# A change to a kernel

A Trainium2 kernel in Tile for eight cores. Each change is traced through the code before it is run; then its result is given, and at the end why.

## The inputs

From the reference program:

~~~python
kernel_name = 'mk_adaln_ffn_d1_seqx_r4_ca6032'
~~~

The reference program's inputs, by name, type and shape, before any split over the cores:

~~~text
x: bfloat16 [8, 512, 256]
cond_256: bfloat16 [8, 64]
L0_cond_q_right: bfloat16 [4, 64]
L0_cond_spectral_gate: bfloat16 [1, 1, 1, 64]
L0_ffn_W_in: bfloat16 [256, 256]
L0_ffn_b_in: bfloat16 [256]
L0_ffn_W_gate: bfloat16 [256, 8]
L0_ffn_b_gate: bfloat16 [8]
L0_ffn_W1: bfloat16 [8, 256, 1024]
L0_ffn_b1: bfloat16 [8, 1024]
L0_ffn_W2: bfloat16 [8, 1024, 256]
L0_ffn_b2: bfloat16 [8, 256]
L0_ffn_W_out: bfloat16 [256, 256]
L0_ffn_b_out: bfloat16 [256]
~~~

## The kernel

This version passes the check below. Lines that stand in the diff are not repeated here, as marked.

~~~python
import concourse.bass as bass
import concourse.tile as tile
from concourse import mybir
BF = mybir.dt.bfloat16
F16 = mybir.dt.float16
F32 = mybir.dt.float32
I32 = mybir.dt.int32
# ... lines 8 to 19 stand in the diff
    return {"x": (("core_a", "core_b", "hbm"), None, None)}
def kernel(tc, ins, outs):
    nc = tc.nc
    out = outs[0]
    ins = {k: v[:] for k, v in ins.items()}
    x = ins["x"]
    V, S, G, PE, SP = nc.vector, nc.scalar, nc.gpsimd, nc.tensor, nc.sync
    with (
        tc.sbuf_pool(name="const", bufs=1) as cp,
        tc.psum_pool(name="acc", bufs=1) as ap,
    ):
        r13 = cp.tile([13, 64], BF, name="r13")
        x_sb = cp.tile([128, 4, 256], BF, name="x_sb")
        win = cp.tile([128, 2, 256], BF, name="win")
        wgate = cp.tile([128, 2, 8], BF, name="wgate")
        rows = cp.tile([1, 520], BF, name="rows")
        binb = cp.tile([128, 256], BF, name="binb")
        b1 = cp.tile([8, 1024], BF, name="b1")
        b2 = cp.tile([8, 256], BF, name="b2")
        wout = cp.tile([128, 2, 256], BF, name="wout")
        SP.dma_start(out=r13[0:8], in_=ins["cond_256"])
        S.dma_start(out=r13[8:12], in_=ins["L0_cond_q_right"])
        SP.dma_start(out=r13[12:13], in_=ins["L0_cond_spectral_gate"].rearrange("a b c d -> (a b c) d"))
        SP.dma_start(out=x_sb[:], in_=x[0].rearrange("(i p) d -> p i d", p=128))
        S.dma_start(out=win[:], in_=ins["L0_ffn_W_in"].rearrange("(k p) c -> p k c", p=128))
        S.dma_start(out=wgate[:], in_=ins["L0_ffn_W_gate"].rearrange("(k p) c -> p k c", p=128))
        S.dma_start(out=rows[:, 0:256], in_=ins["L0_ffn_b_in"].unsqueeze(0))
        S.dma_start(out=rows[:, 256:264], in_=ins["L0_ffn_b_gate"].unsqueeze(0))
        SP.dma_start(out=binb[:], in_=ins["L0_ffn_b_in"].unsqueeze(0).to_broadcast([128, 256]))
        S.dma_start(out=b1[:], in_=ins["L0_ffn_b1"])
        S.dma_start(out=b2[:], in_=ins["L0_ffn_b2"])
        S.dma_start(out=wout[:], in_=ins["L0_ffn_W_out"].rearrange("(k p) c -> p k c", p=128))
        S.dma_start(out=rows[:, 264:520], in_=ins["L0_ffn_b_out"].unsqueeze(0))
        W1 = cp.tile([128, 8 * 2048], BF, name="w1")
        W2 = cp.tile([128, 8 * 2048], BF, name="w2")
        sm = cp.tile([13, 45], BF, name="sm")
        G.memset(sm[:], 0.0)
        for base, row0, table in ((0, 0, LSEL), (16, 8, RSEL)):
            for k, st, step, n, sign in table:
                v = sm[:, base + st : base + st + step * (n - 1) + 1 : step]
                G.affine_select(out=v, in_=v, pattern=[[0, n]], compare_op=ALU.not_equal, fill=float(sign), base=-(row0 + k), channel_multiplier=1)
        G.affine_select(out=sm[:, 32:45], in_=sm[:, 32:45], pattern=[[-1, 13]], compare_op=ALU.not_equal, fill=1.0, base=1, channel_multiplier=1)
        G.affine_select(out=sm[:, 32:33], in_=sm[:, 32:33], pattern=[[0, 1]], compare_op=ALU.not_equal, fill=1.0, base=-12, channel_multiplier=1)
        ident = cp.tile([128, 128], BF, name="ident")
        V.memset(ident[:], 0.0)
# ... lines 65 to 70 stand in the diff
        S.activation(warm[:], half[:, 0:1], ACT.Exp)
        identd = cp.tile([128, 64], BF, name="identd")
# ... lines 73 to 104 stand in the diff
            pq = ps([128, 61], F32, "b0")
            for h in range(2):
                o = pq[64 * h : 64 * h + 64]
                PE.matmul(o[:, 0:8], lhsT=r13[:], rhs=sm[:, 16:32].rearrange("p (k j h) -> p h k j", h=2, j=2)[:, h], start=True, stop=True)
                PE.matmul(o[:, 8:24], lhsT=r13[:], rhs=sm[:, 0:16], start=True, stop=True)
                PE.matmul(o[:, 24:37], lhsT=r13[:], rhs=sm[:, 32:45], start=True, stop=True)
                PE.matmul(o[:, 37:45], lhsT=r13[:], rhs=sm[:, 0:16].rearrange("p (k h j) -> p h k j", h=2, j=4)[:, h], start=True, stop=True)
                PE.matmul(o[:, 45:61], lhsT=r13[:], rhs=sm[:, 16:32], start=True, stop=True)
            cf = cp.tile([128, 61], F32, name="cf")
            V.tensor_copy(cf[:], pq[:])
            sq = cp.tile([128, 12], F32, name="sq")
            ss = cp.tile([128, 2], F32, name="ss")
            V.tensor_mul(sq[:], cf[:, 25:37], cf[:, 25:37])
            prod = cp.tile([128, 2, 2, 4, 4], F32, name="prod")
            V.tensor_mul(
                prod[:, 0],
                cf[:, 8:24].rearrange("p (i k) -> p i k", k=4).unsqueeze(1).to_broadcast([128, 2, 4, 4]),
                cf[:, 0:8].rearrange("p (k j) -> p j k", j=2).unsqueeze(2).to_broadcast([128, 2, 4, 4]),
            )
            V.reduce_sum(ss[:, 0:1], sq[:, 0:8], axis=AX.X)
            V.reduce_sum(ss[:, 1:2], sq[:, 8:12], axis=AX.X)
            V.tensor_mul(
                prod[:, 1],
                cf[:, 37:45].rearrange("p (i k) -> p i k", k=4).unsqueeze(2).to_broadcast([128, 2, 4, 4]),
                cf[:, 45:61].rearrange("p (k j) -> p j k", j=4).unsqueeze(1).to_broadcast([128, 2, 4, 4]),
            )
            V.tensor_scalar_add(ss[:], ss[:], 1e-8)
            rs = cp.tile([128, 2], F32, name="rs")
            G.tensor_tensor(out=rs[:], in0=ss[:], in1=half[:], op=ALU.pow)
            A = cp.tile([128, 16], F32, name="A")
            V.reduce_sum(A[:], prod[:].rearrange("p a b c k -> p (a b c) k"), axis=AX.X)
            scl = cp.tile([128, 1], F32, name="scl")
            V.scalar_tensor_tensor(out=scl[:], in0=rs[:, 0:1], scalar=rs[:, 1:2], in1=cf[:, 24:25], op0=ALU.mult, op1=ALU.mult)
            AA = cp.tile([128, 16], F32, name="AA")
            V.tensor_scalar_mul(AA[:], A[:], scl[:])
            winT = cp.tile([128, 2, 256], BF, name="winT")
            pt = ps([128, 512], BF, "b1")
            for c in range(2):
                for k in range(2):
                    PE.transpose(pt[:, 256 * c + 128 * k : 256 * c + 128 * k + 128], win[:, k, 128 * c : 128 * c + 128], ident[:])
            S.copy(winT[:].rearrange("p a b -> p (a b)"), pt[:])
            xT = cp.tile([128, 2, 512], BF, name="xT")
            for k in range(2):
                pt = ps([128, 512], BF, f"a{k}")
                for i in range(4):
                    PE.transpose(pt[:, 128 * i : 128 * i + 128], x_sb[:, i, 128 * k : 128 * k + 128], ident[:])
                S.copy(xT[:, k, :], pt[:])
            pg = ps([128, 4, 8], F32, "c0")
            for h in range(2):
                for j in range(4):
                    for c in range(2):
                        PE.matmul(pg[64 * h : 64 * h + 64, j, :], lhsT=winT[:, c, 64 * j : 64 * j + 64], rhs=wgate[:, c, :], start=(c == 0), stop=(c == 1))
            wg1 = cp.tile([128, 4, 8], F32, name="wg1")
            S.copy(wg1[:], pg[:])
            pbi = ps([128, 2, 128], F32, "b1")
            for c in range(2):
                PE.matmul(pbi[:, c, :], lhsT=rows[:, 128 * c : 128 * c + 128], rhs=ones[0:1, :], start=True, stop=True)
            binc = cp.tile([128, 2, 128], BF, name="binc")
            S.copy(binc[:], pbi[:])
            plb = ps([128, 8], F32, "c1")
            PE.matmul(plb[:], lhsT=ones[0:1, :], rhs=rows[:, 256:264], start=True, stop=False)
            for c in range(2):
                PE.matmul(plb[:], lhsT=binc[:, c, :], rhs=wgate[:, c, :], start=False, stop=(c == 1))
            lbias = cp.tile([128, 8], F32, name="lbias")
            S.copy(lbias[:], plb[:])
            prw = cp.tile([128, 2, 8, 4], F32, name="prw")
            V.tensor_mul(
                prw[:],
                AA[:, 0:8].rearrange("p (k j) -> p k j", j=4).unsqueeze(2).to_broadcast([128, 2, 8, 4]),
                wg1[:].rearrange("p j e -> p e j").unsqueeze(1).to_broadcast([128, 2, 8, 4]),
            )
            wlf = cp.tile([128, 2, 8], F32, name="wlf")
            V.reduce_sum(wlf[:], prw[:], axis=AX.X)
            wl = cp.tile([128, 2, 2, 8], BF, name="wl")
            V.tensor_copy(wl[:, 0], wlf[:])
            V.tensor_sub(wl[:, 1], wlf[:], wl[:, 0])
            Tb = cp.tile([128, 8, 64], BF, name="Tb")
            for n in range(8):
                if n % 2:
                    S.mul(Tb[:, n, :], identd[:], AA[:, 8 + n : 9 + n])
                else:
                    V.tensor_scalar_mul(Tb[:, n, :], identd[:], AA[:, 8 + n : 9 + n])
            Tbv = Tb[:].rearrange("p (k j) d -> p k (j d)", k=2)
            lg = ps([128, 4, 8], F32, "b0")
            for i in range(4):
                for k in range(2):
                    for q in range(2):
                        PE.matmul(lg[:, i, :], lhsT=xT[:, k, 128 * i : 128 * i + 128], rhs=wl[:, q, k, :], start=(k == 0 and q == 0), stop=(k == 1 and q == 1))
            pw = ps([128, 2, 256], F32, "c0")
            for j in range(2):
                for k in range(2):
                    PE.matmul(pw[:, j, :], lhsT=Tbv[:, k, 128 * j : 128 * j + 128], rhs=win[:, k, :], start=(k == 0), stop=(k == 1))
            weff = cp.tile([128, 2, 256], BF, name="weff")
            S.copy(weff[:], pw[:])
            lgs = cp.tile([128, 4, 8], F32, name="lgs")
            V.tensor_add(lgs[:], lg[:], lbias[:].unsqueeze(1).to_broadcast([128, 4, 8]))
            srt = cp.tile([128, 4, 8], F32, name="srt")
            for i in range(4):
# ... lines 203 to 237 stand in the diff
                for ii in range(2):
                    i = 2 * hf + ii
# ... lines 240 to 298 stand in the diff
            S.activation(ex[:], dl[:], ACT.Exp)
            G.tensor_mul(ex[:], ex[:], mask[:])
            den = cp.tile([128, 4], F32, name="den")
# ... lines 302 to 487 stand in the diff
        every = cp.tile([128, 8, 4, 256], BF, name="every")
        with tc.collective(replica_groups=[list(range(8))], shared_outs=[every[:]], sems=1) as cc:
            (recv,) = cc.sems
            inc = cc.remote_dma_broadcast_einops(
                every[:].rearrange("p r i d -> p r (i d)"), yo[:].rearrange("p i d -> p (i d)"), remote_sem=recv, repeat="R p f -> S p R f"
            )
            cc.wait_inc(recv, inc, acquire=[every[:]])
        for r in range(8):
            SP.dma_start(out=out[r].rearrange("(i p) d -> p i d", p=128), in_=every[:, r])
~~~

## The check

Each version is built for the chip and then run in the instruction-level simulator with its race detector on. The run must end, and the outputs must be finite and agree with the reference within bounds. A version can fail by a data race, a semaphore race, a deadlock, NaN or inf, wrong values, a read of memory that it has not written, or a refusal by the build. The simulator fills memory that was never written with NaN and refuses most reads of bytes that still belong to an earlier tile. Tile gives a tile its slot at its first write; tiles of one tag take their slots in the order in which the code first writes them, while other ready work may be reordered; a deadlock over slots is found when the kernel is built. The race detector takes semaphore waits and drains, with what follows from them, as order. Queue order serves between TensorE's matmuls and transposes, except in the row-tile case below; on another engine it does not order a compute instruction's write after an earlier compute instruction's read, whatever the distance. It also counts as data races, when nothing orders them, two engines on one PSUM bank and 32-partition quadrant, reads included; two matmuls from different row tiles of one tiling mode into one bank and quadrant; and two Pool instructions in which different Q7 cores both read or both write the same 16 partitions, the cores being counted from each operand's start partition. A wait on an engine's compute instruction covers its earlier compute instructions. Most reads of SBUF or PSUM bytes last written under another tensor's name are refused, padding included.

## Change 1, to the kernel above

~~~diff
--- before.py
+++ after.py
@@ -8,12 +8,9 @@
 ALU = mybir.AluOpType
 ACT = mybir.ActivationFunctionType
 AX = mybir.AxisListType
-BLK = 64
-NB = 23
-NBP = NB + 1
-NSLOT = NBP * BLK
-NG = NSLOT // 128
-AT = 3
+NG = 8
+CAP = 512
+NROT = 4
 LSEL = [(0, 0, 5, 4, 1), (1, 4, 10, 2, 1), (1, 1, 10, 2, -1), (2, 7, 1, 2, 1), (2, 2, 11, 2, -1), (3, 9, 3, 2, 1), (3, 3, 3, 2, -1)]
 RSEL = [(0, 0, 5, 4, 1), (1, 1, 13, 2, 1), (1, 4, 7, 2, -1), (2, 2, 5, 2, 1), (2, 8, 5, 2, -1), (3, 3, 6, 2, 1), (3, 6, 6, 2, -1)]
 def input_shard_spec():
@@ -65,6 +62,8 @@
         G.affine_select(out=ident[:], in_=ident[:], pattern=[[-1, 128]], compare_op=ALU.not_equal, fill=1.0, base=0, channel_multiplier=1)
         ones = cp.tile([128, 128], BF, name="ones")
         V.memset(ones[:], 1.0)
+        zeros = cp.tile([1, 512], BF, name="zeros")
+        V.memset(zeros[:], 0.0)
         half = cp.tile([128, 2], F32, name="half")
         V.memset(half[:], -0.5)
         warm = cp.tile([128, 1], F32, name="warm")
@@ -73,32 +72,14 @@
         V.tensor_add(identd[:], ident[:, 0:64], ident[:, 64:128])
         tri = cp.tile([128, 128], BF, name="tri")
         G.affine_select(out=tri[:], in_=ones[:], pattern=[[1, 128]], compare_op=ALU.is_gt, fill=0.0, base=0, channel_multiplier=-1)
-        trii = cp.tile([8, 8], BF, name="trii")
-        G.affine_select(out=trii[:], in_=ones[0:8, 0:8], pattern=[[1, 8]], compare_op=ALU.is_ge, fill=0.0, base=0, channel_multiplier=-1)
-        tri64 = cp.tile([8, 8], BF, name="tri64")
-        V.tensor_scalar_mul(tri64[:], tri[0:8, 0:8], float(BLK))
-        thr = cp.tile([8, 7], F32, name="thr")
-        G.iota(thr[:], pattern=[[BLK, 7]], base=BLK, channel_multiplier=0, allow_small_or_imprecise_dtypes=True)
-        iob = cp.tile([8, NBP], F32, name="iob")
-        G.iota(iob[:], pattern=[[1, NBP]], base=0, channel_multiplier=0, allow_small_or_imprecise_dtypes=True)
-        thb = cp.tile([128, NBP], F32, name="thb")
-        G.iota(thb[:], pattern=[[BLK, NBP]], base=BLK, channel_multiplier=0, allow_small_or_imprecise_dtypes=True)
-        ios0 = cp.tile([128, BLK], F16, name="ios0")
-        G.iota(ios0[:], pattern=[[1, BLK]], base=1, channel_multiplier=0, allow_small_or_imprecise_dtypes=True)
-        rw = cp.tile([128, 4, NBP, 2], BF, name="rw")
-        G.iota(rw[:, :, :, 0], pattern=[[0, 4], [0, NBP]], base=0, channel_multiplier=1, allow_small_or_imprecise_dtypes=True)
-        rt = cp.tile([128, 4, 2], BF, name="rt")
-        G.memset(rt[:], 0.0)
-        for i in range(1, 4):
-            G.memset(rt[:, i, 0:1], 128.0 * i)
+        ra = cp.tile([128, 2, 4, 2], F16, name="ra")
+        for k in range(2):
+            G.iota(ra[:, k, :, 0], pattern=[[128, 4]], base=0, channel_multiplier=1, allow_small_or_imprecise_dtypes=True)
+        ios = cp.tile([128, 1024], F16, name="ios")
+        G.iota(ios[:], pattern=[[1, 1024]], base=1, channel_multiplier=0, allow_small_or_imprecise_dtypes=True)
         iot = cp.tile([128, 512], F16, name="iot")
         G.iota(iot[:], pattern=[[1, 512]], base=0, channel_multiplier=0, allow_small_or_imprecise_dtypes=True)
-        ios = cp.tile([128, NBP, BLK], F16, name="ios")
-        G.iota(ios[:].rearrange("p a b -> p (a b)"), pattern=[[1, NSLOT]], base=1, channel_multiplier=0, allow_small_or_imprecise_dtypes=True)
         po = [ap.tile([128, 2, 256], F32, name=f"po{h}") for h in range(2)]
-        sall = cp.tile([128, NG, 4, 2, BLK], BF, name="sall")
-        s0 = sall[:, 0, :, 0, :]
-        xs = [cp.tile([128, 2, BLK], BF, name=f"xs{q}") for q in range(2)]
         with tc.psum_pool(name="ps", bufs=1) as pp:
             def ps(shape, dt, tag):
                 return pp.tile(shape, dt, name=tag, tag=tag)
@@ -203,35 +184,18 @@
                 V.max(out=srt[:, i, :], in_=lgs[:, i, :])
             mask = cp.tile([128, 4, 8], BF, name="mask")
             V.tensor_tensor(mask[:], lgs[:], srt[:, :, 1:2].to_broadcast([128, 4, 8]), op=ALU.is_ge)
-            sp0 = ps([128, 4], F32, "c1")
-            PE.matmul(sp0[:], lhsT=tri[:], rhs=mask[:, :, 0], start=True, stop=False)
-            for j in range(3):
-                PE.matmul(sp0[:, j + 1 : 4], lhsT=ones[:], rhs=mask[:, j : j + 1, 0].to_broadcast([128, 3 - j]), start=False, stop=False)
-            PE.matmul(sp0[:], lhsT=ones[0:1, :], rhs=ones[0:1, 0:4], start=False, stop=True)
             sl_ps = ps([128, 4, 8], F32, "b1")
             PE.matmul(sl_ps[:], lhsT=tri[:], rhs=mask[:], start=True, stop=False)
             for j in range(3):
                 PE.matmul(sl_ps[:, j + 1 : 4, :], lhsT=ones[:], rhs=mask[:, j : j + 1, :].to_broadcast([128, 3 - j, 8]), start=False, stop=False)
-            pc = ps([8, 1], F32, "b0")
+            PE.matmul(sl_ps[:].rearrange("p i e -> p (i e)"), lhsT=ones[0:1, :], rhs=ones[0:1, 0:32], start=False, stop=True)
+            pc = ps([128, 8], F32, "c1")
             for i in range(4):
-                PE.matmul(pc[:], lhsT=mask[:, i, :], rhs=ones[:, 0:1], start=(i == 0), stop=(i == 3))
-            sl0 = cp.tile([128, 4], F16, name="sl0")
-            V.tensor_mul(sl0[:], sp0[:], mask[:, :, 0])
-            junk = cp.tile([8, 7], F32, name="junk")
-            nbf = cp.tile([8, 1], F32, name="nbf")
-            cnt = cp.tile([8, 1], F32, name="cnt")
-            V.tensor_copy(cnt[:], pc[:])
-            V.tensor_tensor(
-                s0, ios0[:].unsqueeze(1).to_broadcast([128, 4, BLK]), sl0[:].unsqueeze(2).to_broadcast([128, 4, BLK]), op=ALU.is_equal
-            )
-            V.tensor_scalar(out=junk[:], in0=thr[:], scalar1=cnt[:], scalar2=1.0, op0=ALU.is_lt, op1=ALU.add, accum_out=nbf[:])
-            nbb = cp.tile([8, 128], BF, name="nbb")
-            V.tensor_copy(nbb[:], nbf[:].to_broadcast([8, 128]))
-            PE.matmul(sl_ps[:], lhsT=nbb[:], rhs=tri64[:].unsqueeze(1).to_broadcast([8, 4, 8]), start=False, stop=True)
-            pend = ps([1, 8], F32, "c1")
-            PE.matmul(pend[:], lhsT=nbb[:, 0:1], rhs=trii[:], start=True, stop=True)
-            pe_ = ps([8, 1], F32, "b0")
-            PE.matmul(pe_[:], lhsT=trii[:], rhs=nbb[:, 0:1], start=True, stop=True)
+                PE.matmul(pc[:], lhsT=ones[:], rhs=mask[:, i, :], start=(i == 0), stop=(i == 3))
+            icnt = cp.tile([1, 8], I32, name="icnt")
+            V.tensor_scalar_max(icnt[:], pc[0:1, :], 1.0)
+            sl = cp.tile([128, 4, 8], F32, name="sl")
+            V.tensor_mul(sl[:], sl_ps[:], mask[:])
             t_sb = cp.tile([128, 4, 256], BF, name="t_sb")
             for hf in range(2):
                 pt2 = ps([128, 2, 256], F32, f"a{hf}")
@@ -240,59 +204,31 @@
                     for k in range(2):
                         PE.matmul(pt2[:, ii, :], lhsT=xT[:, k, 128 * i : 128 * i + 128], rhs=weff[:, k, :], start=(k == 0), stop=(k == 1))
                     V.tensor_add(t_sb[:, i, :], pt2[:, ii, :], binb[:])
-            px0 = ps([128, 2, BLK], F32, "c0")
-            for h in range(2):
-                for i in range(4):
-                    PE.matmul(px0[:, h, :], lhsT=t_sb[:, i, 128 * h : 128 * h + 128], rhs=s0[:, i, :], start=(i == 0), stop=(i == 3))
-            S.copy(xs[0][:], px0[:])
-            sl = cp.tile([128, 4, 8], F32, name="sl")
-            V.scalar_tensor_tensor(out=sl[:], in0=sl_ps[:], scalar=1.0, in1=mask[:], op0=ALU.add, op1=ALU.mult)
-            base = cp.tile([8, 2], F32, name="base")
-            V.tensor_copy(base[:, 1:2], pe_[:])
-            ends = cp.tile([1, 8], F32, name="ends")
-            V.tensor_copy(ends[:], pend[:])
-            s12 = cp.tile([128, 4, 2], F32, name="s12")
-            ssum = cp.tile([128, 4], F32, name="ssum")
-            V.reduce_max(s12[:, :, 0], sl[:], axis=AX.X)
-            V.reduce_sum(ssum[:], sl[:], axis=AX.X)
-            V.tensor_sub(base[:, 0:1], base[:, 1:2], nbf[:])
-            ecmp = cp.tile([1, NBP, 7], F32, name="ecmp")
-            V.tensor_tensor(
-                ecmp[:], iob[0:1, :].unsqueeze(2).to_broadcast([1, NBP, 7]), ends[:, 0:7].unsqueeze(1).to_broadcast([1, NBP, 7]), op=ALU.is_ge
-            )
-            V.tensor_sub(s12[:, :, 1], ssum[:], s12[:, :, 0])
-            shp = [128, NBP, 4]
-            selc = cp.tile(shp, F32, name="selc")
-            seld = cp.tile(shp, F32, name="seld")
-            sel = cp.tile(shp, F16, name="sel")
-            V.tensor_tensor(selc[:], s12[:, :, 0].unsqueeze(1).to_broadcast(shp), thb[:].unsqueeze(2).to_broadcast(shp), op=ALU.is_le)
-            dsl = cp.tile([128, 4], F32, name="dsl")
-            V.tensor_sub(dsl[:], s12[:, :, 0], s12[:, :, 1])
-            eidx = cp.tile([1, NBP], F32, name="eidx")
-            V.reduce_sum(eidx[:], ecmp[:], axis=AX.X)
-            ge = cp.tile([8, NB], F32, name="ge")
-            oh = cp.tile([8, NB], BF, name="oh")
-            V.tensor_scalar(out=ge[:], in0=iob[:, 0:NB], scalar1=base[:, 0:1], scalar2=None, op0=ALU.is_ge)
-            V.tensor_mul(seld[:], selc[:], dsl[:].unsqueeze(1).to_broadcast(shp))
-            V.scalar_tensor_tensor(out=oh[:], in0=iob[:, 0:NB], scalar=base[:, 1:2], in1=ge[:], op0=ALU.is_lt, op1=ALU.mult)
-            eoff = cp.tile([1, NBP], I32, name="eoff")
-            V.tensor_scalar_mul(eoff[:], eidx[:], 2048.0)
-            V.tensor_add(sel[:], seld[:], s12[:, :, 1].unsqueeze(1).to_broadcast(shp))
-            for b in (1, 2):
-                V.tensor_tensor(
-                    sall[:, b // 2, :, b % 2, :], ios[:, b : b + 1, :].to_broadcast([128, 4, BLK]),
-                    sel[:, b, :].unsqueeze(2).to_broadcast([128, 4, BLK]), op=ALU.is_equal,
-                )
-            pb = ps([128, 10, NB], F32, "c1")
-            for t in range(8):
-                PE.matmul(pb[:, t, :], lhsT=b1[:, 128 * t : 128 * t + 128], rhs=oh[:], start=True, stop=True)
-            for c in range(2):
-                PE.matmul(pb[:, 8 + c, :], lhsT=b2[:, 128 * c : 128 * c + 128], rhs=oh[:], start=True, stop=True)
-            bblk = cp.tile([128, 10, NB], F32, name="bblk")
-            S.copy(bblk[:], pb[:])
             for i in range(4):
                 PE.matmul(po[i // 2][:, i % 2, :], lhsT=ident[:], rhs=x_sb[:, i, :], start=(i % 2 == 0), stop=False)
                 PE.matmul(po[i // 2][:, i % 2, :], lhsT=ones[0:1, :], rhs=rows[:, 264:520], start=False, stop=False)
+            pb = ps([128, 10, 8], F32, "c0")
+            for t in range(10):
+                src = b1[:, 128 * t : 128 * t + 128] if t < 8 else b2[:, 128 * t - 1024 : 128 * t - 896]
+                PE.matmul(pb[:, t, :], lhsT=src, rhs=ident[0:8, 0:8], start=True, stop=True)
+            bcol = cp.tile([128, 10, 8], F32, name="bcol")
+            S.copy(bcol[:], pb[:])
+            cnt = cp.tile([128, 8], F32, name="cnt")
+            incl = cp.tile([128, 8], F32, name="incl")
+            base = cp.tile([128, 8], F32, name="base")
+            ibase = cp.tile([1, 8], I32, name="ibase")
+            V.tensor_copy(cnt[:], pc[:])
+            V.tensor_tensor_scan(out=incl[:], data0=cnt[:], data1=cnt[:], initial=0.0, op0=ALU.add, op1=ALU.bypass)
+            V.tensor_sub(base[:], incl[:], cnt[:])
+            V.tensor_scalar_min(ibase[:], base[0:1, :], 1024.0)
+            slg = cp.tile([128, 4, 8], F32, name="slg")
+            V.tensor_mul(slg[:], mask[:], base[:].unsqueeze(1).to_broadcast([128, 4, 8]))
+            V.tensor_add(slg[:], slg[:], sl[:])
+            s12 = cp.tile([128, 2, 4], F32, name="s12")
+            ssum = cp.tile([128, 4], F32, name="ssum")
+            V.reduce_max(s12[:, 0], slg[:], axis=AX.X)
+            V.reduce_sum(ssum[:], slg[:], axis=AX.X)
+            V.tensor_sub(s12[:, 1], ssum[:], s12[:, 0])
             dl = cp.tile([128, 4, 8], F32, name="dl")
             G.tensor_sub(dl[:], lgs[:], srt[:, :, 0:1].to_broadcast([128, 4, 8]))
             ex = cp.tile([128, 4, 8], F32, name="ex")
@@ -302,186 +238,221 @@
             V.reduce_sum(den[:], ex[:], axis=AX.X)
             V.reciprocal(den[:], den[:])
             w1e = cp.tile([128, 4, 8], F32, name="w1e")
-            V.tensor_tensor(w1e[:], sl[:], s12[:, :, 0:1].to_broadcast([128, 4, 8]), op=ALU.is_equal)
+            V.tensor_tensor(w1e[:], slg[:], s12[:, 0].unsqueeze(2).to_broadcast([128, 4, 8]), op=ALU.is_equal)
             V.tensor_mul(w1e[:], w1e[:], ex[:])
             wm = cp.tile([128, 4], F32, name="wm")
             V.reduce_sum(wm[:], w1e[:], axis=AX.X)
-            w12 = cp.tile([128, 3, 4], F32, name="w12")
-            V.tensor_mul(w12[:, 0], wm[:], den[:])
-            V.tensor_scalar(out=w12[:, 1], in0=w12[:, 0], scalar1=-1.0, scalar2=1.0, op0=ALU.mult, op1=ALU.add)
-            V.tensor_sub(w12[:, 2], w12[:, 0], w12[:, 1])
-            wsel = cp.tile(shp, F32, name="wsel")
-            G.tensor_mul(wsel[:], selc[:], w12[:, 2].unsqueeze(1).to_broadcast(shp))
-            G.tensor_add(rw[:, :, :, 1].rearrange("p i b -> p b i"), wsel[:], w12[:, 1].unsqueeze(1).to_broadcast(shp))
-        mids = [cp.tile([128, 8, BLK], BF, name=f"mid{q}") for q in range(2)]
-        eo = cp.tile([128, 2, NSLOT], BF, name="eo")
+            V.tensor_mul(ra[:, 0, :, 1], wm[:], den[:])
+            V.tensor_scalar(out=ra[:, 1, :, 1], in0=ra[:, 0, :, 1], scalar1=-1.0, scalar2=1.0, op0=ALU.mult, op1=ALU.add)
+        se = [cp.tile([128, 4, CAP], BF, name=f"se{q}") for q in range(3)]
+        sab = cp.tile([128, 2, 4, 1024], BF, name="sab")
+        xs = [cp.tile([128, 2, CAP], BF, name=f"xs{q}") for q in range(2)]
+        mids = [cp.tile([128, 8, CAP], BF, name=f"mid{q}") for q in range(2)]
+        eo = cp.tile([128, 2, 1024 + CAP], BF, name="eo")
         Pm = [cp.tile([128, 512], BF, name=f"P{g}") for g in range(NG)]
         ys = [cp.tile([128, 256], BF, name=f"y{g}") for g in range(NG)]
         tkw = cp.tile([128, NG, 2], F32, name="tkw")
-        names = ["sW%d" % e for e in range(8)] + ["sC", "sS", "sX", "sMa", "sMd", "sA", "pA", "pD", "pX", "pE", "sE", "sT", "sP", "pT", "pY", "sY", "pC"]
+        names = [f"sW{j}" for j in range(16)] + ["sS", "sA", "sD", "sE0", "sE1", "pR", "pE", "sQ", "sT", "sP", "pC"]
         sem = {n: tc.alloc_semaphore(n) for n in names}
         with tc.psum_pool(name="ffn", bufs=1) as fp:
-            pma = fp.tile([128, 512], F32, name="pma")
-            pmd_ = fp.tile([128, 512], F32, name="pmd")
-            px = fp.tile([128, 2, 256], F32, name="px")
-            ptk = fp.tile([128, 2, 256], F32, name="ptk")
-            pe2 = fp.tile([128, 2, 256], F32, name="pe2")
-            py = fp.tile([128, 2, 256], F32, name="py")
-            pmd = pmd_[:, 0 : (8 - AT) * BLK].rearrange("p (t s) -> p t s", s=BLK)
+            rot = [fp.tile([128, 512], F32, name=f"rot{q}") for q in range(NROT)]
+            pe2 = [fp.tile([128, 512], F32, name=f"pe{h}") for h in range(2)]
+            prog, uses = [], []
+            def use(kind, a, t, eng):
+                prog.append(("use", len(uses)))
+                uses.append((kind, a, t, eng))
+            for h in range(2):
+                use("X", 0, h, "A")
+            for e in range(8):
+                for t in range(8):
+                    use("M", e, t, "D" if t % 2 else "A")
+                    if t >= 3:
+                        prog.append(("W", e, t - 3))
+                    if t in (4, 5) and e < 7:
+                        use("X", e + 1, t - 4, "A")
+                    if e == 2 and t == 7:
+                        use("T", 0, 0, "D")
+                for t in range(5, 8):
+                    prog.append(("W", e, t))
+            for g in range(NG):
+                use("Y", g, 0, "D" if g % 2 else "A")
+                if g >= 3:
+                    prog.append(("C", g - 3))
+            for g in range(NG - 3, NG):
+                prog.append(("C", g))
+            nth = {"A": 0, "D": 0}
+            order = []
+            for kind, a, t, eng in uses:
+                nth[eng] += 1
+                order.append((eng, nth[eng]))
+            at = {u[:3]: i for i, u in enumerate(uses)}
             done = {
-                (sem["pC"], NG): [W1, W2, eo, *xs, *mids, pma, pmd_, px, ptk, pe2, py, *po, sall, ios, sel, bblk, eoff, t_sb, wout, *ys, *Pm, iot, tkw, rw, rt],
+                (sem["pC"], NG): [W1, W2, eo, *xs, *mids, *rot, *pe2, *po, *se, sab, ios, iot, sl, s12, ra, bcol, icnt, ibase, t_sb, wout, *ys, *Pm, tkw, zeros],
             }
-            final = dict(
-                sC=8, sS=NB - 3, sX=NB - 1, sMa=NB, sMd=NB, sA=NB, pA=NB, pD=NB, pX=NB - 1, pE=NB, sE=NB,
-                sT=NG, sP=NG, pT=NG, pY=NG, sY=NG, **{f"sW{e}": 32 for e in range(8)},
-            )
+            final = dict(sS=8, sA=nth["A"], sD=nth["D"], sE0=8, sE1=8, pR=len(uses), pE=8, sQ=8, sT=1, sP=NG, **{f"sW{j}": 16 for j in range(16)})
             for n, v in final.items():
                 done[(sem[n], v)] = []
             with tc.tile_critical(name="ffn", done=done):
                 for e in range(8):
-                    sl_ = slice(2048 * e, 2048 * e + 2048)
-                    SP.dma_start(out=W1[:, sl_].rearrange("p (k c) -> p k c", k=2), in_=ins["L0_ffn_W1"][e].rearrange("(k p) c -> p k c", p=128)).then_inc(sem[f"sW{e}"], 16)
-                    SP.dma_start(out=W2[:, sl_].rearrange("p (k c) -> p k c", k=8), in_=ins["L0_ffn_W2"][e].rearrange("(k p) c -> p k c", p=128)).then_inc(sem[f"sW{e}"], 16)
+                    q = slice(2048 * e, 2048 * e + 2048)
+                    SP.dma_start(out=W1[:, q].rearrange("p (k c) -> p k c", k=2), in_=ins["L0_ffn_W1"][e].rearrange("(k p) c -> p k c", p=128)).then_inc(sem[f"sW{2 * e}"], 16)
+                    SP.dma_start(out=W2[:, q].rearrange("p (k c) -> p k c", k=8), in_=ins["L0_ffn_W2"][e].rearrange("(k p) c -> p k c", p=128)).then_inc(sem[f"sW{2 * e + 1}"], 16)
+                def shape(eng, e):
+                    n = eng.value_load(icnt[0:1, e : e + 1], min_val=1, max_val=CAP)
+                    r = eng.shape_register(e)
+                    eng.move_shape([r], [[(1, n)]])
+                    return r
+                def evac(eng, u, r):
+                    kind, a, t, _ = uses[u]
+                    eng.wait_ge(sem["pR"], u + 1)
+                    inc = sem["sA" if eng is S else "sD"]
+                    b = rot[u % NROT]
+                    if kind == "X":
+                        eng.activation(xs[a % 2][:, t, :].shape_from_register(r), b[:].shape_from_register(r), ACT.Copy).then_inc(inc, 1)
+                    elif kind == "M":
+                        o, i_ = mids[a % 2][:, t, :].shape_from_register(r), b[:].shape_from_register(r)
+                        if eng is S:
+                            eng.activation(o, i_, ACT.Relu, bias=bcol[:, t, a : a + 1]).then_inc(inc, 1)
+                        else:
+                            eng.tensor_scalar(out=o, in0=i_, scalar1=bcol[:, t, a : a + 1], scalar2=0.0, op0=ALU.add, op1=ALU.max).then_inc(inc, 1)
+                    elif kind == "T":
+                        eng.tensor_copy(tkw[:], b[:, 0 : 2 * NG].rearrange("p (g c) -> p g c", c=2)).then_inc(inc, 1)
+                    else:
+                        (eng.copy if eng is S else eng.tensor_copy)(ys[a][:], b[:, 0:256]).then_inc(inc, 1)
+                def evac_e(eng, e, h, r):
+                    o = eng.value_load(ibase[0:1, e : e + 1], min_val=0, max_val=1024)
+                    eng.wait_ge(sem["pE"], e + 1)
+                    dst = eo[:, h, bass.ds(o, CAP)]
+                    src = pe2[h][:]
+                    if eng is S:
+                        ii = eng.activation(dst, src, ACT.Identity, bias=bcol[:, 8 + h, e : e + 1])
+                    else:
+                        ii = eng.tensor_scalar(out=dst, in0=src, scalar1=bcol[:, 8 + h, e : e + 1], scalar2=None, op0=ALU.add)
+                    ii.then_inc(sem[f"sE{h}"], 1)
+                def mine(letter, e):
+                    return [u for u, (kind, a, t, eng) in enumerate(uses) if eng == letter and at_expert[u] == e]
+                at_expert, cur = {}, -1
+                for step in prog:
+                    if step[0] == "use":
+                        kind, a, t, eng = uses[step[1]]
+                        if kind == "M":
+                            cur = a
+                        if kind == "Y":
+                            cur = 8
+                        at_expert[step[1]] = cur
+                ra_ = [None] * 9
+                ra_[0] = shape(S, 0)
+                for u in mine("A", -1):
+                    evac(S, u, ra_[0])
                 for e in range(8):
-                    SP.wait_ge(sem[f"sW{e}"], 32)
-                    SP.sem_inc(sem["sC"], 1)
-                for b in range(3, NB):
+                    if e < 7:
+                        ra_[e + 1] = shape(S, e + 1)
+                    for u in mine("A", e):
+                        evac(S, u, ra_[uses[u][1]])
+                    evac_e(S, e, 0, ra_[e])
+                for u in mine("A", 8):
+                    evac(S, u, None)
+                def make_s(e, r):
+                    if e >= 3:
+                        V.wait_ge(sem["pR"], at[("X", e - 3, 1)] + 1)
                     for i in range(4):
-                        ii = G.tensor_scalar(out=sall[:, b // 2, i, b % 2, :], in0=ios[:, b, :], scalar1=sel[:, b, i : i + 1], scalar2=None, op0=ALU.is_equal)
+                        ii = V.tensor_scalar(
+                            out=se[e % 3][:, i, :].shape_from_register(r), in0=ios[:, 0:CAP].shape_from_register(r),
+                            scalar1=sl[:, i, e : e + 1], scalar2=None, op0=ALU.is_equal,
+                        )
                     ii.then_inc(sem["sS"], 1)
-                def evac_e(b):
-                    V.wait_ge(sem["pE"], b + 1)
-                    V.tensor_tensor(
-                        eo[:, :, BLK * b : BLK * b + BLK], pe2[:, :, 0:BLK], bblk[:, 8:10, b : b + 1].to_broadcast([128, 2, BLK]), op=ALU.add
-                    ).then_inc(sem["sE"], 1)
-                def tok_copy(g):
-                    V.wait_ge(sem["pT"], g + 1)
-                    n = 64 if g < NG - 1 else 0
-                    ii = V.tensor_copy(tkw[0:64, g, :], ptk[0:64, 0, 0:2])
-                    if n:
-                        ii = V.tensor_copy(tkw[64:128, g, :], ptk[64:128, 0, 2:4])
-                    ii.then_inc(sem["sT"], 1)
-                def make_P(g):
-                    V.wait_ge(sem["sT"], g + 1)
-                    n = 128 if g < NG - 1 else 64
+                def make_sab(k, i):
+                    V.tensor_scalar(out=sab[:, k, i, :], in0=ios[:], scalar1=s12[:, k, i : i + 1], scalar2=None, op0=ALU.is_equal).then_inc(sem["sQ"], 1)
+                def make_p(g):
+                    V.wait_ge(sem["sD"], order[at[("T", 0, 0)]][1])
                     V.tensor_scalar(
-                        out=Pm[g][0:n], in0=iot[0:n], scalar1=tkw[0:n, g, 0:1], scalar2=tkw[0:n, g, 1:2], op0=ALU.is_equal, op1=ALU.mult
+                        out=Pm[g][:], in0=iot[:], scalar1=tkw[:, g, 0:1], scalar2=tkw[:, g, 1:2], op0=ALU.is_equal, op1=ALU.mult
                     ).then_inc(sem["sP"], 1)
-                for b in range(NB):
-                    m = mids[b % 2]
-                    V.wait_ge(sem["pD"], b + 1)
-                    V.tensor_tensor(
-                        m[:, AT:8, :], pmd, bblk[:, AT:8, b : b + 1].to_broadcast([128, 8 - AT, BLK]), op=ALU.add
-                    ).then_inc(sem["sA"], 1)
-                    if b % 2 == 0 and b:
-                        tok_copy(b // 2 - 1)
-                    V.wait_ge(sem["sA"], b + 1)
-                    V.tensor_scalar_max(m[:, AT:8, :], m[:, AT:8, :], 0.0).then_inc(sem["sMd"], 1)
-                    if b % 2 == 0 and b:
-                        make_P(b // 2 - 1)
-                    if b:
-                        evac_e(b - 1)
-                tok_copy(NG - 1)
-                make_P(NG - 1)
-                evac_e(NB - 1)
-                def evac_y(g):
-                    n = 128 if g < NG - 1 else 64
-                    S.wait_ge(sem["pY"], g + 1)
-                    S.copy(ys[g][0:n], py[0:n, 0]).then_inc(sem["sY"], 1)
-                def relu(b):
-                    S.wait_ge(sem["pA"], b + 1)
-                    for t in range(AT):
-                        ii = S.activation(mids[b % 2][:, t, :], pma[:, BLK * t : BLK * t + BLK], ACT.Relu, bias=bblk[:, t, b : b + 1])
-                    ii.then_inc(sem["sMa"], 1)
-                def evac_x(b):
-                    S.wait_ge(sem["pX"], b)
-                    S.copy(xs[b % 2][:], px[:, :, 0:BLK]).then_inc(sem["sX"], 1)
-                relu(0)
-                evac_x(1)
-                for b in range(NB):
-                    if b + 1 < NB:
-                        relu(b + 1)
-                    if b + 2 < NB:
-                        evac_x(b + 2)
-                    if b >= 3 and b % 2:
-                        evac_y((b - 3) // 2)
-                evac_y(NG - 2)
-                evac_y(NG - 1)
-                def dispatch(b):
-                    for h in range(2):
+                rd = [None] * 9
+                for e in range(2):
+                    rd[e] = shape(V, e)
+                    make_s(e, rd[e])
+                extra = {0: [(make_sab, 0, i) for i in range(4)], 1: [(make_sab, 1, i) for i in range(4)]}
+                for g in range(NG):
+                    extra.setdefault(3 + g // 2, []).append((make_p, g))
+                for e in range(8):
+                    ex_ = list(extra.get(e, []))
+                    for n, u in enumerate(mine("D", e)):
+                        evac(V, u, rd[uses[u][1]])
+                        if ex_:
+                            f, *args = ex_.pop(0)
+                            f(*args)
+                        if n == 1 and e + 2 < 8:
+                            rd[e + 2] = shape(V, e + 2)
+                            make_s(e + 2, rd[e + 2])
+                    for f, *args in ex_:
+                        f(*args)
+                    evac_e(V, e, 1, rd[e])
+                for u in mine("D", 8):
+                    evac(V, u, None)
+                seen = {"A": 0, "D": 0}
+                def need(u):
+                    eng, n = order[u]
+                    if seen[eng] < n:
+                        seen[eng] = n
+                        PE.wait_ge(sem["sA" if eng == "A" else "sD"], n)
+                for h in range(2):
+                    PE.matmul(pe2[h][:], lhsT=zeros[:, 0:128], rhs=zeros[:], start=True, stop=True)
+                rp = [None] * 8
+                rp[0] = shape(PE, 0)
+                for step in prog:
+                    if step[0] == "use":
+                        u = step[1]
+                        kind, a, t, eng = uses[u]
+                        b = rot[u % NROT]
+                        if u >= NROT:
+                            need(u - NROT)
+                        if kind == "X":
+                            if t == 0:
+                                if a:
+                                    rp[a] = shape(PE, a)
+                                PE.wait_ge(sem["sS"], a + 1)
+                            for i in range(4):
+                                mm = PE.matmul(b[:].shape_from_register(rp[a]), lhsT=t_sb[:, i, 128 * t : 128 * t + 128], rhs=se[a % 3][:, i, :].shape_from_register(rp[a]), start=(i == 0), stop=(i == 3))
+                        elif kind == "M":
+                            if t == 0:
+                                PE.wait_ge(sem[f"sW{2 * a}"], 16)
+                                need(at[("X", a, 1)])
+                            for k in range(2):
+                                mm = PE.matmul(b[:].shape_from_register(rp[a]), lhsT=W1[:, 2048 * a + 1024 * k + 128 * t : 2048 * a + 1024 * k + 128 * t + 128], rhs=xs[a % 2][:, k, :].shape_from_register(rp[a]), start=(k == 0), stop=(k == 1))
+                        elif kind == "T":
+                            PE.wait_ge(sem["sQ"], 8)
+                            for g in range(NG):
+                                for i in range(4):
+                                    for k in range(2):
+                                        mm = PE.matmul(b[:, 2 * g : 2 * g + 2], lhsT=sab[:, k, i, 128 * g : 128 * g + 128], rhs=ra[:, k, i, :], start=(i == 0 and k == 0), stop=(i == 3 and k == 1))
+                        else:
+                            if a == 0:
+                                PE.wait_ge(sem["sE0"], 8)
+                                PE.wait_ge(sem["sE1"], 8)
+                            for h in range(2):
+                                mm = PE.matmul(b[:, 0:256], lhsT=eo[:, h, 128 * a : 128 * a + 128], rhs=wout[:, h, :], start=(h == 0), stop=(h == 1))
+                        mm.then_inc(sem["pR"], 1)
+                    elif step[0] == "W":
+                        _, e, t = step
+                        if t == 0:
+                            PE.wait_ge(sem[f"sW{2 * e + 1}"], 16)
+                            if e:
+                                PE.wait_ge(sem["sE0"], e)
+                                PE.wait_ge(sem["sE1"], e)
+                        need(at[("M", e, t)])
+                        for h in range(2):
+                            c = 2048 * e + 256 * t + 128 * h
+                            mm = PE.matmul(pe2[h][:].shape_from_register(rp[e]), lhsT=W2[:, c : c + 128], rhs=mids[e % 2][:, t, :].shape_from_register(rp[e]), start=(t == 0), stop=(t == 7))
+                        if t == 7:
+                            mm.then_inc(sem["pE"], 1)
+                    else:
+                        g = step[1]
+                        PE.wait_ge(sem["sP"], g + 1)
+                        need(at[("Y", g, 0)])
                         for i in range(4):
-                            mm = PE.matmul(px[:, h, 0:BLK], lhsT=t_sb[:, i, 128 * h : 128 * h + 128], rhs=sall[:, b // 2, i, b % 2, :], start=(i == 0), stop=(i == 3))
-                            if h == 0 and i == 0 and b >= 3:
-                                mm._wait_ge(sem["sS"], b - 2)
-                    mm.then_inc(sem["pX"], 1)
-                off = {}
-                def w1(b):
-                    if b:
-                        PE.wait_ge(sem["sMa"], b)
-                    off[b] = r = PE.value_load(eoff[0:1, b : b + 1], min_val=0, max_val=7 * 2048)
-                    PE.wait_ge(sem["sC"], PE.to_reg((r >> 11) + 1))
-                    for t in range(8):
-                        for k in range(2):
-                            mm = PE.matmul(pma[:, BLK * t : BLK * t + BLK] if t < AT else pmd[:, t - AT, :], lhsT=W1[:, bass.ds(r + (1024 * k + 128 * t), 128)], rhs=xs[b % 2][:, k, :], start=(k == 0), stop=(k == 1))
-                            if t == 0 and k == 0 and b:
-                                mm._wait_ge(sem["sX"], b)
-                            if t == AT and k == 0 and b:
-                                mm._wait_ge(sem["sA"], b)
-                        if t == AT - 1:
-                            mm.then_inc(sem["pA"], 1)
-                    mm.then_inc(sem["pD"], 1)
-                def w2(b):
-                    r = off.pop(b)
-                    if b:
-                        PE.wait_ge(sem["sE"], b)
-                    for t in range(8):
-                        for h in range(2):
-                            mm = PE.matmul(pe2[:, h, 0:BLK], lhsT=W2[:, bass.ds(r + (256 * t + 128 * h), 128)], rhs=mids[b % 2][:, t, :], start=(t == 0 and h == 0), stop=(t == 7 and h == 1))
-                            if h == 0 and t in (0, AT):
-                                mm._wait_ge(sem["sMa" if t == 0 else "sMd"], b + 1)
-                    mm.then_inc(sem["pE"], 1)
-                def tokw(g):
-                    if g:
-                        PE.wait_ge(sem["sT"], g)
-                    nb = 2 if g < NG - 1 else 1
-                    for i in range(4):
-                        for part in range(2):
-                            rhs = rt[:, i : i + 1, :].to_broadcast([128, nb, 2]) if part else rw[:, i, 2 * g : 2 * g + nb, :]
-                            mm = PE.matmul(ptk[0 : 64 * nb, 0, 0 : 2 * nb], lhsT=sall[:, g, i, 0:nb, :].rearrange("p b s -> p (b s)"), rhs=rhs, start=(i == 0 and part == 0), stop=(i == 3 and part == 1))
-                    mm.then_inc(sem["pT"], 1)
-                def y(g):
-                    n = 128 if g < NG - 1 else 64
-                    PE.wait_ge(sem["sE"], min(2 * g + 2, NB))
-                    for h in range(2):
-                        mm = PE.matmul(py[0:n, 0, :], lhsT=eo[:, h, 128 * g : 128 * g + n], rhs=wout[:, h, :], start=(h == 0), stop=(h == 1))
-                    mm.then_inc(sem["pY"], 1)
-                def combine(g):
-                    n = 128 if g < NG - 1 else 64
-                    PE.wait_ge(sem["sP"], g + 1)
-                    for i in range(4):
-                        mm = PE.matmul(po[i // 2][:, i % 2, :], lhsT=Pm[g][0:n, 128 * i : 128 * i + 128], rhs=ys[g][0:n, :], start=False, stop=(g == NG - 1 and i % 2 == 1))
-                        if i == 0:
-                            mm._wait_ge(sem["sY"], g + 1)
-                    mm.then_inc(sem["pC"], 1)
-                w1(0)
-                dispatch(1)
-                for b in range(NB):
-                    if b + 1 < NB:
-                        w1(b + 1)
-                    if b + 2 < NB:
-                        dispatch(b + 2)
-                    if b % 2:
-                        tokw(b // 2)
-                    w2(b)
-                    if b >= 3 and b % 2:
-                        y((b - 3) // 2)
-                    if b >= 4 and b % 2 == 0:
-                        combine((b - 4) // 2)
-                tokw(NG - 1)
-                y(NG - 2)
-                combine(NG - 2)
-                y(NG - 1)
-                combine(NG - 1)
+                            mm = PE.matmul(po[i // 2][:, i % 2, :], lhsT=Pm[g][:, 128 * i : 128 * i + 128], rhs=ys[g][:], start=False, stop=(g == NG - 1 and i % 2 == 1))
+                        mm.then_inc(sem["pC"], 1)
         yo = cp.tile([128, 4, 256], BF, name="yo")
         for h in range(2):
             (S.copy if h else V.tensor_copy)(yo[:, 2 * h : 2 * h + 2, :], po[h][:])
~~~

### Trace

1. The hunks, in order.
 - Constants: `BLK`, `NB`, `NBP`, `NSLOT` and `AT` go; `NG = 8`, `CAP = 512` and `NROT = 4` come.
 - Setup: `zeros` [1,512] is added. The iotas become `ra` (F16), `ios` (F16, 1..1024) and `iot`. `sall` and the early `xs` go.
 - Routing: `sl_ps` (tag b1) gets a ones matmul, `pc` (tag c1) becomes [128,8], and `icnt` and `sl` are formed.
 - Middle: `pb` (tag c0), `bcol`, `base` by a scan, `ibase`, `slg`, `s12`.
 - Weights: `ra[:, k, :, 1]`.
 - FFN: tiles `se`, `sab`, `xs`, `mids`, `eo`, `Pm`, `ys`; PSUM `rot` x4 and `pe2` x2. The semaphore list and `final` are new, as are the programs on SP, S, V and PE.

2. Space. Two `po` banks, four `rot` and two `pe` give eight banks of 2 KiB, which is all of PSUM. The six tags a0, a1, b0, b1, c0, c1 with the two `po` also give eight. In SBUF the large tiles are W1 and W2 at 32 KiB each, `sab` 16, `mids` 16, `every` 16, `se` 12, `Pm` 8, `eo` 6, `xs` 4 and `ys` 4: 146 KiB, with the small tiles well under 208.

3. Routing values. `sl_ps` is the exclusive rank in an expert plus `ones[0:1]` times ones, so rank + 1, and `sl` masks it. `pc` puts the counts on all partitions, so `pc[0:1, :]` is valid for `icnt`, at least 1 and at most 512. `base` is the inclusive scan less the count, provided bypass returns op0's result. The Trainium skill does not say, so this stays a small doubt. `slg` reaches 1024, which `ios` in F16 holds exactly. The larger slot's weight goes to `ra[:, 0]`, its complement to `ra[:, 1]`, both matching `s12`.

4. Tags. b1 goes pt, pbi, sl_ps; c1 goes plb, pc; c0 goes pg, pw, pb. Each earlier tile is copied out before the next is written, and no reader of an old tile waits on a newer one. No slot cycle forms.

5. The schedule. `prog` begins X(0,0), X(0,1); for e = 0: M0..M3, W0, M4, W1, X(1,0), M5, W2, X(1,1), M6, W3, M7, W4, then W5..W7. T follows M(2,7) and its W. There are 16 X + 64 M + 1 T + 8 Y = 89 uses, and each ends in `mm.then_inc(sem["pR"], 1)`, so pR ends at 89. Reuse of `rot[u % 4]` is gated by `need(u - NROT)`, and S and V evacuate their uses in `uses` order, so the nth count matches.

6. Does S or V stall behind an expert's end? `evac_e(S, e, 0, ...)` waits for pE at e + 1, met after W(e,7), which needs evacuations up to M(e,7) only; X(e+1) was evacuated earlier in `mine("A", e)`. V's `make_s(e + 2)` waits for X(e-1,1), already issued, and X(e+1) needs sS at e + 2, given during expert e - 1. `make_sab` runs four times in each of experts 0 and 1, so sQ reaches 8 before T. `make_p` starts in expert 3, after T's evacuation in expert 2. These streams run through.

7. Buffer reuse. `xs[a % 2]` is rewritten after pR of X(a), and PE issued the readers M(a-2) before that; matmuls complete in program order according to the Trainium skill's TensorE page. `mids` holds the same way through W(a-2). `se[e % 3]` waits on X(e-3,1). `pe2` is rewritten only after `PE.wait_ge(sem["sE0"], e)` and sE1. That wait also orders overlapping `eo` writes: evacuation e + 1 follows pE = e + 2, whose matmuls followed sE0 = e + 1. `make_p` reads `tkw` after a wait on sD, so V's own read-after-write is ordered.

8. Unwritten columns? X, M and W use the same n from `icnt` on each engine. `pe2` is read at all 512 columns, and the zeros matmul writes them first; `start=True` clears bits, not data (the Trainium skill's PSUM page). `eo` from `base` to `base + 512` gets finite filler that later experts overwrite, with the upper end 1024 + 512 = 1536 being the tile's width. The 1024 slots read by Y are all written.

9. Bank conflicts. S reads `pe2[0]`, V reads `pe2[1]`, and each `rot` bank has one writer and one reader in turn. T's eight groups share a bank but run one after another, so the bits cleared by a later start harm no open sum. This closes. The F16 `ra` against BF `sab` in T is a mixed 16-bit matmul, on which the Trainium skill does not say.

10. Semaphores against `final`, one by one.
 - sW0..sW15: one DMA each, 16.
 - sS: eight `make_s`, 8. sQ: 8. sE0 and sE1: 8 each. pE: 8. sP: 8. pC: 8.
 - sA, sD: `nth` counts, matched by `evac`.
 - sT: `final` says `sT=1`. Which instruction increments it?
 The evacuation of T is `eng.tensor_copy(tkw[:], ...).then_inc(inc, 1)`, with `inc = sem["sA" if eng is S else "sD"]`. T is declared with eng "D", so it increments sD. `make_p` waits on `sem["sD"]` too. In the removed code `tok_copy` ended in `ii.then_inc(sem["sT"], 1)`; that line is gone, and no new line replaces it.

11. What rests on sT. `for n, v in final.items(): done[(sem[n], v)] = []` hands `(sT, 1)` to `tc.tile_critical(name="ffn", done=done)`. Every other entry is a value that its semaphore truly reaches, and in the old code each was as well, so the entries state the values at which the section has finished. If the end of the section waits for sT to be at least 1, that wait has no increment to meet it and stays blocked for ever. The empty tile list leaves one question: whether an entry with no tile produces a wait. The printed lines do not show the builder. Listing 26 semaphores with empty lists serves little unless their values are awaited before the semaphores are released, which favours a wait.

12. Weighing. Data flow, buffer reuse and banks close in steps 5 to 9; the riskiest new access is the overlapping `eo` write, closed by `PE.wait_ge(sem["sE0"], e)`. One fault stands: the completion value `sT=1` that nothing produces. It holds on every schedule if the entry is awaited. Lesser doubts are the scan's bypass and the mixed 16-bit matmul. The forecast is a wait that never ends, found by the build or the simulator.

Verdict before the run: it deadlocks (chance of passing: 27 in 100).

### Result

The version deadlocked.

~~~text
concourse.bass_interp.DeadlockException: Deadlock detected!
 Core 2 deadlocked waiting for Sem97 (barrier_Pool_Activation_PE_DVE_SP_release), sem=0 is_ge 1 in instruction I-2148
 Core 2 deadlocked waiting for Sem97 (barrier_Pool_Activation_PE_DVE_SP_release), sem=0 is_ge 1 in instruction I-2146
~~~

## Trying a fix

Steps 10 and 11 found it: `final` awaits `sT=1`, which nothing increments. The message names the consequence: core 2 waits for Sem97, the barrier release, at 0 in I-2148 and I-2146, likely because a participant is held on `sT`. The unused semaphore and its completion value must go.

~~~diff
--- before.py
+++ after.py
@@ -253,5 +253,5 @@
         ys = [cp.tile([128, 256], BF, name=f"y{g}") for g in range(NG)]
         tkw = cp.tile([128, NG, 2], F32, name="tkw")
-        names = [f"sW{j}" for j in range(16)] + ["sS", "sA", "sD", "sE0", "sE1", "pR", "pE", "sQ", "sT", "sP", "pC"]
+        names = [f"sW{j}" for j in range(16)] + ["sS", "sA", "sD", "sE0", "sE1", "pR", "pE", "sQ", "sP", "pC"]
         sem = {n: tc.alloc_semaphore(n) for n in names}
         with tc.psum_pool(name="ffn", bufs=1) as fp:
@@ -290,5 +290,5 @@
                 (sem["pC"], NG): [W1, W2, eo, *xs, *mids, *rot, *pe2, *po, *se, sab, ios, iot, sl, s12, ra, bcol, icnt, ibase, t_sb, wout, *ys, *Pm, tkw, zeros],
             }
-            final = dict(sS=8, sA=nth["A"], sD=nth["D"], sE0=8, sE1=8, pR=len(uses), pE=8, sQ=8, sT=1, sP=NG, **{f"sW{j}": 16 for j in range(16)})
+            final = dict(sS=8, sA=nth["A"], sD=nth["D"], sE0=8, sE1=8, pR=len(uses), pE=8, sQ=8, sP=NG, **{f"sW{j}": 16 for j in range(16)})
             for n, v in final.items():
                 done[(sem[n], v)] = []
~~~

Every remaining entry is reached: `sA` 52, `sD` 37, `pR` 89, `sS`, `sQ`, `sE0`, `sE1`, `pE` and `sP` 8, and each weight semaphore 16. The evacuation of T counts in `sD`, on which `make_p` already waits, so no order is lost. What the deadlock may have hidden is a race late in the section or wrong values from the scan with bypass or the mixed 16-bit matmul. The recounted streams close, so passing is likelier than not. Chance of passing: 80 in 100.

The patched version passed the check.

The run confirms that the section ends without the `sT` entry; it did not run on a chip. The patch cures the fault, adds no order and gives up nothing: T's evacuation still counts in `sD`. The cause says that semaphore and value "must go"; a T increment of `sT` would also meet `sT=1`. The `names` hunk was not tested alone. That the entry holds a barrier participant was a guess at left-out lines.

## Why change 1 failed

The rule is that every count given in `done` must be reached, even where its tile list is empty. It comes from the code together with the repair's result, as the lines that turn an entry into a wait are not printed. Before the change `tok_copy` ran `NG` times, each time ending in an increment of `sT`, and so met `sT=NG`.

The Trainium skill's hang page gives unsatisfiable semaphore waits as a cause of hangs, so a chip would likely hang on the same wait.

The trace in hindsight. The forecast was right. Step 10 decided it, and step 11 rightly took an entry with an empty list to produce a wait: the patched version drops only the allocation and the entry, and it ends. Recounted and holding: 89 uses, 26 entries in `final`, 146 KiB of large tiles, columns up to 1536, and the start of `prog`.

The patched version's pass settles, in the simulator, the doubts about the scan's bypass and about F16 `ra` against BF `sab`. It has both unchanged.

To carry over. When a critical section is written or rewritten, match every entry of its completion list to increments in the code that reach its value, including entries whose tile list is empty. A job that moves from its own semaphore to a shared one, as T's evacuation did here, can leave such an entry behind.
